# A change to a kernel

A Trainium2 kernel in raw Bass. Each change is traced through the code before it is run; then its result is given, and at the end why.

## The inputs

From the reference program:

~~~python
kernel_name = 'mk_seq_postln_d1_jaxref_r4_c37fb6'
~~~

The reference program's inputs, by name, type and shape:

~~~text
L0_attn_x: float32 [4, 2048, 256]
L0_attn_w_in: float32 [768, 256]
L0_attn_b_in: float32 [768]
L0_attn_w_out: float32 [256, 256]
L0_attn_b_out: float32 [256]
L0_attn_w1: float32 [1024, 256]
L0_attn_b1: float32 [1024]
L0_attn_w2: float32 [256, 1024]
L0_attn_b2: float32 [256]
L0_attn_ln1_g: float32 [256]
L0_attn_ln1_b: float32 [256]
L0_attn_ln2_g: float32 [256]
L0_attn_ln2_b: float32 [256]
L0_ffn_gate_W: float32 [8, 256]
L0_ffn_gate_b: float32 [8]
L0_ffn_wi_W: float32 [1024, 256]
L0_ffn_wi_b: float32 [1024]
L0_ffn_wo_W: float32 [256, 1024]
L0_ffn_wo_b: float32 [256]
L0_ffn_lora_A: float32 [8, 4, 256]
L0_ffn_lora_B: float32 [8, 1024, 4]
~~~

## The kernel

This version passes the check below. Parts that the changes do not touch are left out, as marked.

~~~python
from contextlib import ExitStack
import concourse.bass as bass
from concourse import mybir
F32 = mybir.dt.float32
F32R = mybir.dt.float32r
ALU = mybir.AluOpType
ACT = mybir.ActivationFunctionType
AX = mybir.AxisListType
P = 128
B, T, D = 4, 2048, 256
H, HD = 16, 16
STRIDE = 8
F = 1024
E, R = 8, 4
EPS = 1e-5
NT = T // P
KT = D // P
LAST = B - 1
FT = F // P
NQ = NT // STRIDE
QW = NQ * P
AT = 2
# ... lines 23 to 25 left out
CT = 4
# ... lines 27 to 29 left out
PR = 2 * HD
VW = HD + 1
HROWS = 3 * HD
SROWS = HROWS + 2
HALF = P // 2
UNITS = 2 * NQ
PIECES = T // 512
MPP = NQ * PIECES
# ... lines 38 to 54 stand in the diff
for _b in range(B):
    _beside = ([("F", _b - 1, 3)] if _b else []) + [("M", _b, 1)] + ([("M", _b - 1, 0)] if _b else []) + [("M", _b, 2), ("M", _b, 3)]
# ... lines 57 to 68 left out
def build_steps():
    steps = []
    put = steps.append
    pending = []
    def down(half):
        if len(pending) <= LAG:
            return
        i = pending[0]
        put(("dn", i, half))
        if half == 1:
            pending.pop(0)
            if i % FT == FT - 1:
                put(("sum", i // FT))
# ... lines 82 to 88 left out
    def piece(b, q, part):
# ... lines 90 to 105 left out
        else:
# ... lines 107 to 112 left out
            if q and q + XB - 1 < NA:
                put(("ldx", b, CHUNKS[q + XB - 1]))
    def pieces(b):
# ... lines 116 to 132 stand in the diff
    mine = [0]
    def mx(b):
        m = mine[0]
        if m < PAIRS * MPP:
            put(("mx", b, m // MPP, m % MPP))
            mine[0] += 1
            if m % MPP == MPP - 1:
                put(("ng", b, m // MPP))
# ... lines 141 to 161 stand in the diff
                extra.setdefault(j, []).extend(s)
# ... lines 163 to 219 stand in the diff
        def scores(s):
            put(("sc", b, s // KK, s % KK))
# ... lines 222 to 224 left out
        def weighted(s):
            if s >= 0:
                put(("at", b, s // KK, s % KK))
                if s % KK == KK - 1:
                    put(("or", b, s // KK))
# ... lines 230 to 243 stand in the diff
                put(("kld", b, p + 2))
# ... lines 245 to 254 left out
        def step(s):
            scores(s)
            maxima(s)
# ... lines 258 to 294 stand in the diff
        first, middle, third, last = blocks_of("tail", b)
        def items(k, extra, ended):
# ... lines 297 to 317 stand in the diff
            put(("dn", i, 0))
# ... lines 319 to 336 left out
        mine[0] = 0
# ... lines 338 to 344 left out
for _s in STEPS:
    _kinds[_s[0]] = _kinds.get(_s[0], 0) + 1
    assert _s not in COUNT, _s
    COUNT[_s] = _kinds[_s[0]]
def N(*step):
    return COUNT[step]
# ... lines 351 to 354 left out
for _s in STEPS:
    if _s[0] in ("l2a", "la"):
        LN[_s] = len(LN)
        LN_STEPS.append(_s)
NORMED, FINAL = {}, {}
# ... lines 360 to 371 stand in the diff
for _s in STEPS:
# ... lines 373 to 377 left out
    _banks = []
    if _w == "wt":
        _banks = [bank_of(_s[1])]
    elif _w in ALONE:
        _banks = [UP if _beside else OUT]
    elif _w == "pt":
        _banks = [IN]
    elif _w in ("pk", "pq"):
        _banks = [KQ]
# ... lines 387 to 393 stand in the diff
        _banks = [OUT]
    elif _w == "up" and _s[2] == 0:
        _banks = [UP]
    elif _w == "dn" and _s[1] % FT == 0:
        _banks = [DOWN + _s[2]]
    if _banks:
        BANK[_s] = _banks[0]
# ... lines 401 to 409 left out
for _s in STEPS:
# ... lines 411 to 424 left out
for _s in STEPS:
# ... lines 426 to 435 left out
for _s in STEPS:
    if _s[0] == "kld":
        _k = _s[2] % SLOTS
# ... lines 439 to 450 stand in the diff
    return g
# ... lines 452 to 461 stand in the diff
    with ctx:
        top = [nc.sbuf_base]
        def place(name, shape, dt, at=None):
# ... lines 465 to 468 left out
            if at is None:
                at = -(-top[0] // 32) * 32
# ... lines 471 to 479 left out
        wup_at = -(-top[0] // 32) * 32
# ... lines 481 to 483 left out
        ga = keep("ga", [P, KT, GW], F32R)
# ... lines 485 to 487 left out
        crow = keep("crow", [P, D])
# ... lines 489 to 492 left out
        cols = keep("cols", [P, 64])
# ... lines 494 to 503 left out
        mx = keep("mx", [P, 2, PIECES, UNITS])
# ... lines 505 to 508 left out
        turned_at = -(-top[0] // 32) * 32
        turned = [[keep(f"turned{i}{s}", [P, KT, CW], F32R) for s in "hl"] for i in range(2)]
        hid_at = -(-top[0] // 32) * 32
        hid = [[keep(f"hid{i}{s}", [P, CW], F32R) for s in "hl"] for i in range(RING)]
        rows_at = -(-top[0] // 32) * 32
# ... lines 514 to 516 left out
        us = keep("us", [P, CT, UROWS])
        gcopy = keep("gcopy", [P, CT, GW])
        uall = keep("uall", [P, CT, E + ER])
        pickm = keep("pickm", [P, CT])
        picke = keep("picke", [P, CT, E])
# ... lines 522 to 528 left out
        SLOT = 9216
        kslot = [place(f"kslot{i}", [P, T], F32R, r0 + SLOT * i)[0] for i in range(SLOTS)]
        qslot = [place(f"qslot{i}", [P, QW], F32R, r0 + SLOT * i + 8192)[0] for i in range(SLOTS)]
# ... lines 532 to 546 left out
        def stage(at, limit, *items):
            tiles = []
            for name, shape in items:
                t, at = place(name, shape, F32, at)
                tiles.append(t)
            assert at <= limit, (items, at, limit)
            return tiles
        half_at = turned_at + (hid_at - turned_at) // 2
        nwin, nwout = stage(turned_at, half_at, ("nwin", [P, 6, D]), ("nwout", [P, KT, D]))
        nw1, = stage(half_at, hid_at, ("nw1", [P, FT, D]))
        nw2, lnb, wof = stage(hid_at, rows_at, ("nw2", [P, KT, F]), ("lnb", [P, 2, D]), ("wof", [P, KT, D]))
        nwi, = stage(rows_at + 4 * CT * D, ust_at, ("nwi", [P, FT, D]))
        nlb, nga, lbs, wibc = stage(ust_at, gel_at, ("nlb", [P, E, FT, R]), ("nga", [E + ER, D]), ("lbs", [P, FT, UROWS]),
                                    ("wibc", [P, FT]))
        junk, cvb, boutr, vecs = stage(gel_at, m0, ("junk", [P, D]), ("cvb", [P, KT, P]), ("boutr", [P, D]), ("vecs", [18, P]))
        nwo, = stage(wup_at, turned_at, ("nwo", [P, KT, F]))
        ps = ctx.enter_context(nc.psum_tensor("ps", [P, 8, 512], F32))
        x1_d = nc.dram_tensor("x1_d", [B, P, NQ, STRIDE, D], F32, kind="Internal").ap()
        xs_d = nc.dram_tensor("xs_d", [B, P, NQ, STRIDE, D], F32, kind="Internal").ap()
        y_d = nc.dram_tensor("y_d", [B, P, NQ, STRIDE, D], F32, kind="Internal").ap()
# ... lines 567 to 569 left out
        G1, G2, BIN, B1C, BINS, B1S, QB = 0, 2, 4, 10, 18, 24, 32
        wload = [sem(f"wload{i}") for i in range(13)]
        vturn = sem("vturn")
        p_const, p_ident = sem("p_const"), sem("p_ident")
        d_setup, a_setup, pe_setup = sem("d_setup"), sem("a_setup"), sem("pe_setup")
# ... lines 575 to 591 left out
        vare_done, rstd_done, norm_done, final_done = sem("vare_done"), sem("rstd_done"), sem("norm_done"), sem("final_done")
# ... lines 593 to 597 left out
        maxmm_done, maxr_done, negm_done, negs_done = (
            sem("maxmm_done"), sem("maxr_done"), sem("negm_done"), sem("negs_done"))
# ... lines 600 to 608 left out
        up_done, act_done, hi_done, lo_done = sem("up_done"), sem("act_done"), sem("hi_done"), sem("lo_done")
        half_done, down_done, sum_done = sem("half_done"), sem("down_done"), sem("sum_done")
        gate_done, gatec_done, pick_done = sem("gate_done"), sem("gatec_done"), sem("pick_done")
        pickt_done, ust_done = sem("pickt_done"), sem("ust_done")
# ... lines 613 to 622 left out
        def _(sp):
# ... lines 624 to 647 left out
            def step(what, *a):
# ... lines 649 to 769 left out
                elif what == "fb":
                    h = a[0]
                    _, bb, n = BLOCKS[-1]
                    sp.wait_ge(fnorm_done, AT * (h + 1))
                    sp.dma_start(o_v[bb, :, h, 2 * n:2 * n + 2, :], rows[ROW_OF[len(BLOCKS) - 1]][:, 2 * h:2 * h + 2, :]).then_inc(fst, 16)
                elif what == "st":
                    w, bb, n = BLOCKS[a[0]]
# ... lines 777 to 783 stand in the diff
            for s in STEPS:
# ... lines 785 to 789 left out
        def _(pool):
# ... lines 791 to 793 left out
            for e in range(E):
                nc.gpsimd.memset(rank[:, e:e + 1], float(E - e)).then_inc(p_const, 1)
            pool.wait_ge(p_ident, 1)
            nc.gpsimd.affine_select(out=ident[:], in_=ident[:], compare_op=ALU.not_equal, fill=1.0, base=0,
                                    pattern=[[-1, P]], channel_multiplier=1).then_inc(p_ident, 1)
# ... lines 799 to 807 stand in the diff
                    nc.gpsimd.tensor_tensor(arstd[:, i, :], avare[:, i, :], mhalf[:, 0:AT], ALU.pow).then_inc(arstd_done, 1)
                elif what == "xc":
# ... lines 810 to 812 left out
                    if n > 4:
                        k, v = X1_STORE[(b, c)]
                        pool.wait_ge(x1st[k], v - 16)
# ... lines 816 to 821 stand in the diff
                    pool.wait_ge(anorm_done, AT * N("pb", b, c))
                    pool.wait_ge(xc_done, n)
                    if n == 1:
                        pool.wait_ge(wload[11], 16)
                    nc.gpsimd.tensor_tensor(x_c[:], x_c[:], brow[:, None, :].to_broadcast([P, AT, D]), ALU.add).then_inc(xb_done, 1)
# ... lines 827 to 846 left out
                elif what == "opj":
# ... lines 848 to 851 left out
                    nc.gpsimd.tensor_tensor(xg[:], xg[:], x1, ALU.add).then_inc(xsg_done, 1)
                elif what in ("l2a", "la"):
# ... lines 854 to 864 stand in the diff
                    h = a[0]
                    pool.wait_ge(fvare_done, h + 1)
                    nc.gpsimd.tensor_tensor(arstd[:, h, :], avare[:, h, :], mhalf[:, 0:AT], ALU.pow).then_inc(frstd_done, 1)
# ... lines 868 to 880 left out
        def _(act):
            def group(k):
                    what, i = SG[k]
                    at = bank_of(k)
                    act.wait_ge(pe_setup, k + 1)
# ... lines 886 to 892 stand in the diff
                        nc.scalar.activation(wa[0][:, i, 0:512], bank, ACT.Copy, scale=cols[:, G1 + i:G1 + i + 1]
                                             ).then_inc(a_setup, 1)
                    elif what == "vo":
                        nc.scalar.activation(wa[0][:, i, 512:1024], bank, ACT.Copy, scale=cols[:, G1 + i:G1 + i + 1]
                                             ).then_inc(a_setup, 1)
                    elif what in ("upM", "upF"):
                        kt, half = i // 2, i % 2
                        s = cols[:, G2 + kt:G2 + kt + 1] if what == "upM" else 1.0
                        nc.scalar.activation(wup[what[2]][0][:, kt, 512 * half:512 * half + 512], bank, ACT.Copy,
                                             scale=s).then_inc(a_setup, 1)
                    elif what in ("dnM", "dnF"):
                        nc.scalar.activation(wdn[what[2]][0][:, 2 * i:2 * i + 2, :].rearrange("p k d -> p (k d)"), bank,
                                             ACT.Copy).then_inc(a_setup, 1)
                    elif what == "ga":
                        act.wait_ge(p_const, 2 + E)
                        nc.scalar.activation(ga[:, :, 0:E + ER], ps[:, at, 0:2 * (E + ER)].rearrange(
                            "p (k n) -> p k n", k=KT), ACT.Copy).then_inc(a_setup, 1)
                    elif what == "bst":
# ... lines 911 to 919 stand in the diff
                    setup()
                elif what == "wt":
# ... lines 922 to 1023 left out
        def _(dve):
            chain = [0]
            def link(ins, hold=True):
                chain[0] += 1
                ins.then_inc(d_setup, 1)
                if hold:
                    dve.wait_ge(d_setup, chain[0])
            def setup():
# ... lines 1032 to 1036 left out
                dve.wait_ge(wload[0], 16)
                dve.wait_ge(wload[2], 32)
                for m in range(6):
# ... lines 1040 to 1062 stand in the diff
                def third(i):
                    return lbs[:, :, ER * i:ER * i + ER].rearrange("p m (e r) -> p m e r", r=R)
# ... lines 1065 to 1069 left out
            def group(k):
                what, i = SG[k]
                if what == "bst":
                    return
                dve.wait_ge(pe_setup, k + 1)
                dve.wait_ge(a_setup, casts(k))
                bank = ps[:, bank_of(k), :]
                if what == "crow":
                    link(nc.vector.tensor_tensor(crow[:], bank[:, 0:D], boutr[:], ALU.add), False)
                elif what == "wout":
                    link(nc.vector.tensor_tensor(wo[1][:].rearrange("p k d -> p (k d)"), bank,
                                                 wo[0][:].rearrange("p k d -> p (k d)"), ALU.subtract), False)
                elif what in ("qk", "vo"):
                    o = 0 if what == "qk" else 512
                    link(nc.vector.scalar_tensor_tensor(out=wa[1][:, i, o:o + 512], in0=bank, scalar=cols[:, G1 + i:G1 + i + 1],
                                                        in1=wa[0][:, i, o:o + 512], op0=ALU.mult, op1=ALU.subtract), False)
                elif what == "upM":
                    kt, o = i // 2, 512 * (i % 2)
                    link(nc.vector.scalar_tensor_tensor(out=wup["M"][1][:, kt, o:o + 512], in0=bank,
                                                        scalar=cols[:, G2 + kt:G2 + kt + 1], in1=wup["M"][0][:, kt, o:o + 512],
                                                        op0=ALU.mult, op1=ALU.subtract), False)
                elif what == "upF":
                    kt, o = i // 2, 512 * (i % 2)
                    link(nc.vector.tensor_tensor(wup["F"][1][:, kt, o:o + 512], bank, wup["F"][0][:, kt, o:o + 512],
                                                 ALU.subtract), False)
                elif what in ("dnM", "dnF"):
                    w = wdn[what[2]]
                    link(nc.vector.tensor_tensor(w[1][:, 2 * i:2 * i + 2, :].rearrange("p k d -> p (k d)"), bank,
                                                 w[0][:, 2 * i:2 * i + 2, :].rearrange("p k d -> p (k d)"), ALU.subtract), False)
                elif what == "ga":
                    link(nc.vector.tensor_tensor(
                        ga[:, :, E + ER:GW], bank[:, 0:GW].rearrange("p (k n) -> p k n", k=KT),
                        ga[:, :, 0:E + ER], ALU.subtract), False)
                    lora()
                assert chain[0] == lows(k), (k, chain[0], lows(k))
            def ln_a(k, y):
                j = k % 2
                for i in range(CT):
                    nc.vector.bn_stats(stats[:, j, i, :], y[:, i, :]).then_inc(stat_done, 1)
                dve.wait_ge(stat_done, CT * (k + 1))
# ... lines 1110 to 1116 stand in the diff
                    nc.vector.bn_aggr(mv[:, j, i, :], stats[:, j, i, :]).then_inc(aggr_done, 1)
                dve.wait_ge(aggr_done, CT * (k + 1))
                if k >= 2:
                    dve.wait_ge(rstd_done, k - 1)
                nc.vector.tensor_scalar(vare[:, j, :], mv[:, j, :, 1], EPS, None, ALU.add).then_inc(vare_done, 1)
            def ln_b(k, y):
                j = k % 2
                dve.wait_ge(rstd_done, k + 1)
                for i in range(CT):
                    nc.vector.tensor_scalar(y[:, i, :], y[:, i, :], mv[:, j, i, 0:1], rstd[:, j, i:i + 1],
                                            ALU.subtract, ALU.mult).then_inc(norm_done, 1)
            def pick(k, part):
                g = N("ga", k)
                if part == 0:
# ... lines 1131 to 1169 stand in the diff
                    i = (n - 1) % 2
# ... lines 1171 to 1216 left out
                elif what == "mx":
                    p, j = a[1:]
                    n = N("mx", *a)
                    g = N("ng", b, p)
                    dve.wait_ge(maxmm_done, n)
# ... lines 1222 to 1228 stand in the diff
                    dve.wait_ge(maxr_done, MPP * g)
# ... lines 1230 to 1236 left out
                    best = negm[:].rearrange("p (e t) -> p e t", e=2)
# ... lines 1238 to 1288 left out
                elif what == "tn":
                    k, part = a
# ... lines 1291 to 1293 left out
                elif what == "sum":
# ... lines 1295 to 1301 left out
                    for h in range(2):
                        dve.wait_ge(half_done if h == 0 else down_done, FT * (k + 1))
                        part = flat(y[:, 2 * h:2 * h + 2, :])
                        nc.vector.tensor_tensor(part, part, ps[:, DOWN + h, :], ALU.add).then_inc(sum_done, 1)
# ... lines 1306 to 1312 stand in the diff
                elif what == "fa":
# ... lines 1314 to 1328 left out
                elif what == "fb":
# ... lines 1330 to 1332 left out
                    for t in range(AT):
                        at = AT * h + t
# ... lines 1335 to 1339 left out
        def _(pe):
            mm = nc.tensor.matmul
            def three(o, l, r, start, stop):
                mm(o, l[0], r[0], start=start, stop=False, skip_group_check=True)
                mm(o, l[0], r[1], start=False, stop=False, skip_group_check=True)
# ... lines 1345 to 1351 stand in the diff
                        return nc.tensor.transpose(o[0:n, col:col + rows], src, ident[0:rows, 0:rows])
                    if what == "wout":
                        pe.wait_ge(wload[1], 16)
# ... lines 1355 to 1357 left out
                    elif what == "qk":
                        pe.wait_ge(wload[0], 16)
# ... lines 1360 to 1366 stand in the diff
                            last = mm(o[:, D:2 * D], nwin[:, 4 + m, P * i:P * i + P], wof[:, m, :], start=m == 0, stop=m == 1)
                    elif what == "crow":
                        pe.wait_ge(d_setup, CVB)
                        for m in range(KT):
                            last = mm(o[:, 0:D], cvb[:, m, :], wof[:, m, :], start=m == 0, stop=m == 1)
                    elif what in ("upM", "upF"):
                        pe.wait_ge(wload[4 if what == "upM" else 6], 16)
                        w = nw1 if what == "upM" else nwi
                        kt, half = i // 2, i % 2
# ... lines 1376 to 1392 left out
            def setup():
# ... lines 1394 to 1403 stand in the diff
                        pe.wait_ge(a_setup, casts(a[0]))
                        pe.wait_ge(d_setup, lows(a[0]))
# ... lines 1406 to 1439 left out
            def step(what, *a):
                b = a[0] if a else None
                if what == "setup":
                    setup()
# ... lines 1444 to 1449 stand in the diff
                if what == "pt":
                    n = N("pt", b, a[1])
                    pe.wait_ge(anorm_done, AT * n)
                    for k in range(KT):
                        for i in range(AT):
                            last = nc.tensor.transpose(ps[:, IN, AW * k + P * i:AW * k + P * i + P], xn[i][:, P * k:P * k + P], ident[:])
                    last.then_inc(ta_done, 1)
# ... lines 1457 to 1462 stand in the diff
                            last = three(ps[:, KQ, AW * m:AW * (m + 1)], [w[:, k, D + P * m:D + P * m + P] for w in wa],
                                         [h[:, k, :] for h in t], m == 0 and k == 0, k == KT - 1)
                    last.then_inc(kmm_done, 1)
# ... lines 1466 to 1471 stand in the diff
                                     [w[:, k, 2 * D:2 * D + n] for w in wa], k == 0, k == KT - 1)
# ... lines 1473 to 1481 left out
                elif what == "mx":
                    p, j = a[1:]
                    piece, t = j // NQ, j % NQ
                    if j == 0:
# ... lines 1486 to 1492 stand in the diff
                    pe.wait_ge(negs_done, 2 * N("ng", *a))
                    nc.tensor.transpose(ps[0:2 * UNITS, bank, 0:P], negs[:].rearrange("p e h t -> p (e h t)"), ident[:]
                                        ).then_inc(mturn_done, 1)
                elif what == "sc":
                    p, kk = a[1:]
                    if kk == 0:
                        pe.wait_ge(mcp, 32 * N("mt", b, p))
                    for i in range(2):
                        at = P * (2 * kk + i)
                        for e in range(2):
                            half = slice(HALF * e, HALF * e + SROWS)
# ... lines 1504 to 1506 left out
                elif what == "at":
                    p, kk = a[1:]
                    n = N("at", *a)
                    pe.wait_ge(exp_done, n)
                    for i in range(2):
                        for e in range(2):
                            v = ((2 * kk + i) * H + 2 * p + e) * VW
                            at = PR * (2 * i + e)
# ... lines 1515 to 1565 left out
                elif what == "pi":
# ... lines 1567 to 1569 left out
                    last.then_inc(pickt_done, 1)
                elif what == "up":
                    i, k = a
# ... lines 1573 to 1580 stand in the diff
                                 k == 0, w == "M" and k == KT - 1)
                    if w == "F" and k == KT - 1:
                        if f == 0:
                            pe.wait_ge(ust_done, N("pi", blk))
# ... lines 1585 to 1587 left out
                elif what == "dn":
                    i, h = a
                    blk, f = i // FT, i % FT
                    pe.wait_ge(lo_done, i + 1)
                    for j in range(2):
                        at = P * (2 * h + j)
# ... lines 1594 to 1616 left out
~~~

## The check

Each version is built for the chip and then run in the instruction-level simulator with its race detector on. The run must end, and the outputs must be finite and agree with the reference within bounds. A version can fail by a data race, a semaphore race, a deadlock, NaN or inf, wrong values, a read of memory that it has not written, or a refusal by the build. The simulator fills memory that was never written with NaN and refuses most reads of bytes that still belong to an earlier tile.

## Change 1, to the kernel above

~~~diff
--- before.py
+++ after.py
@@ -38,17 +38,16 @@
 KK = NT // 2
 STEPS_B = PAIRS * KK
 SLOTS = 3
-EARLY = 2 * MPP
 LEAD = MPP + MPP // 2
+EARLY = LEAD
 ER = E * R
 UROWS = 3 * ER + 2
 GW = 2 * (E + ER)
 LAG = 2
 RING = 3
 ROWS = 3
-PICKA, PICKB = 6, 6
-NPICK = PICKA + PICKB
-FIRST, MEND, GROUPS = 6, 14, 25
+NPICK = 12
+FIRST, BIAS_AT, MEND, GROUPS = 6, 10, 14, 25
 CHUNKS = [2, 3, 4, 5, 6, 7, 0, 1]
 PLACE = {c: q for q, c in enumerate(CHUNKS)}
 BLOCKS, PHASE = [], []
@@ -116,17 +115,20 @@
         return [(b, q, part) for q in range(NA) for part in range(3)]
     def out_chain(b):
         return [[("ot", b, PAIRS - 1)], [("ott", b)], [("opj", b)], [("stg", b)]]
-    def after(k, f):
+    def after(k, f, at):
         if k < 0:
             return
+        what = BLOCKS[k][0]
         if f == 2:
             put(("la", k))
-        elif f == 4:
+        if what == "M" and f == at:
             put(("lb", k))
-        elif f == 5:
+        if what == "F" and f in (3, 4):
+            put(("lf", k, f - 3))
+        if f == (at + 1 if what == "M" else 5):
             put(("st", k))
     def rows_in(k, f, at):
-        if f == 0 and BLOCKS[k][0] == "M":
+        if f == (3 if k == 1 else 0) and BLOCKS[k][0] == "M":
             put(("ld", k))
         if f == at and PHASE[k][0] != "tail" and k + 2 < len(BLOCKS) - 1 and BLOCKS[k + 2][0] == "F":
             put(("ld", k + 2))
@@ -141,21 +143,22 @@
     def projection(b):
         blocks = blocks_of("projection", b)
         todo = pieces(b)
-        extra = {}
-        first = 0
+        extra, weights = {}, {}
         if b == 0:
             k = blocks[0]
-            now = {0: (6, 7), 1: (8, 9), 2: (10,), 3: (11,), 4: (12,), 5: (13,)}
+            now = {0: (5, 6, 7), 1: (8, 9)}
             for j in range(9):
                 piece(*todo.pop(0))
                 for g in now.get(j, ()):
                     put(("wt", g))
-                for s in {5: [("l2a", k)], 6: [("l2b", k)], 7: [("tn", k, 0)], 8: [("tn", k, 1), ("pa", b, CHUNKS[4])]}.get(j, []):
+                for s in {5: [("l2a", k), ("bi", 0)], 6: [("l2b", k), ("bi", 1), ("tn", k, 0)], 7: [("tn", k, 1)],
+                          8: [("pa", b, CHUNKS[4])]}.get(j, []):
                     put(s)
-            for j in range(MEND, GROUPS):
-                extra[j - MEND] = [("wt", j)]
+            weights = {0: (10, 11), 1: (12, 13)}
+            for g in range(MEND, GROUPS):
+                weights[2 + g - MEND] = (g,)
             share = [3, 2, 3, 2, 3, 2]
-            early = LEAD
+            twos = (10, 12, 14, 16, 17, 19)
         else:
             k = blocks[1]
             for j, s in enumerate(out_chain(b - 1)):
@@ -163,57 +166,66 @@
             for j, s in {3: [("l2l", k)], 5: [("l2a", k)], 6: [("l2b", k)]}.items():
                 extra.setdefault(j, []).extend(s)
             share = [2] * 7 + [4] + [2] * 4
-            early = EARLY
+            twos = (16, 17, 24, 25, 32, 33)
         n = FT * len(blocks)
         ended = None
         for j in range(n):
             i = FT * blocks[0] + j
             k, f = i // FT, i % FT
-            ready = k + 1 if k + 1 < len(BLOCKS) else None
+            ready = k + 1
+            usual = BLOCKS[ready][0] if not (b and j < FT) else None
             now = [todo.pop(0) for _ in range(min(share[j] if j < len(share) else 0, len(todo)))]
             put(("up", i, 0))
             put(("up", i, 1))
             pending.append(i)
             if now:
                 piece(*now.pop(0))
+            for g in weights.get(j, ()):
+                put(("wt", g))
+            if usual == "F" and f == 7:
+                put(("pi", ready))
             down(0)
+            if usual == "M" and f == 7:
+                put(("tn", ready, 1))
+            if j == n - 1:
+                put(("sc", b, 0, 0))
+                mx(b)
             down(1)
             put(("ev", i))
             if b and j == 7:
-                put(("tn", k + 1, 0))
+                put(("tn", ready, 0))
             if now:
                 piece(*now.pop(0))
             if b and j == 7:
-                put(("tn", k + 1, 1))
+                put(("tn", ready, 1))
             while now:
                 piece(*now.pop(0))
-            after(k - 1, f)
-            rows_in(k, f, 7)
             for s in extra.get(j, []):
                 put(s)
+            if usual == "M":
+                for s in {0 if j >= FT else 2: [("l2l", ready)], 3: [("l2a", ready)], 4: [("l2b", ready)],
+                          6: [("tn", ready, 0)]}.get(f, []):
+                    put(s)
+            elif usual == "F":
+                for s in {2: [("tn", ready, 0)], 3: [("tn", ready, 1), ("xw", ready)], 4: [("ga", ready)],
+                          5: [("pick", ready, 0), ("pick", ready, 1)], 6: [("pick", ready, 2), ("pick", ready, 3)]}.get(f, []):
+                    put(s)
+            after(k - 1, f, 5)
+            rows_in(k, f, 7)
             if ended is None and not todo:
                 ended = j
             if ended is not None:
                 if j == ended + 1:
                     put(("stx", b, CHUNKS[-1]))
-                if j in (ended + 2, ended + 4, ended + 6):
-                    put(("kld", b, (j - ended) // 2 - 1))
-                d = j - ended - 5
-                if d >= 0 and (mine[0] < early) and (d % 3 != 2 or n - j <= early - mine[0]):
+                if j in (ended + 2, ended + 4, ended + 10):
+                    put(("kld", b, (ended + 2, ended + 4, ended + 10).index(j)))
+                if j in twos:
+                    mx(b)
                     mx(b)
                 if j == n - 4:
                     put(("mt", b, 0))
                     put(("mtd", b, 0))
-            if not (b and j < FT):
-                if BLOCKS[ready][0] == "M":
-                    for s in {0 if j >= FT else 2: [("l2l", ready)], 3: [("l2a", ready)], 5: [("l2b", ready)], 6: [("tn", ready, 0)],
-                              7: [("tn", ready, 1)]}.get(f, []):
-                        put(s)
-                else:
-                    for s in {3: [("tn", ready, 0)], 4: [("tn", ready, 1), ("xw", ready)], 5: [("ga", ready)],
-                              6: [("pick", ready, 0), ("pick", ready, 1)], 7: [("pi", ready)]}.get(f, []):
-                        put(s)
-        assert mine[0] == early, mine
+        assert mine[0] == EARLY + 1, mine
     def attention(b):
         blocks = blocks_of("attention", b)
         n = FT * len(blocks)
@@ -230,14 +242,16 @@
         alone = []
         def turns(s):
             p, kk = s // KK, s % KK
-            if p and kk == (1 if len(blocks) == 2 else 3):
+            if p and kk == 1:
                 alone.append([("ot", b, p - 1)])
             if kk == 4 and p + 1 < PAIRS:
                 alone.insert(0, [("mt", b, p + 1), ("mtd", b, p + 1)])
-        def turned_out(s, hook):
-            if alone and (alone[0][0][0] == "mt" or len(blocks) == 2 or s % KK in (0, 7) or not hook):
+        def turned_out(s, taken):
+            if alone and (alone[0][0][0] == "mt" or len(blocks) == 2 or s % KK in (0, 7) or not taken):
                 for one in alone.pop(0):
                     put(one)
+                return True
+            return taken
         def moves(s):
             p, kk = s // KK, s % KK
             if kk == 1 and p and p + 2 < PAIRS:
@@ -258,37 +272,46 @@
             weighted(s - 1)
             turns(s)
             moves(s)
-        s, hook = 0, []
-        ahead = 2 if len(blocks) == 2 else 0
+        s, hook = 1, []
+        places = [(0, 2, 4, 7)] * 2 if len(blocks) == 2 else [(0, 2, 3, 7), (0, 1, 3, 7), (1, 2, 4, 7)]
         for quarter in range(4 * n):
+            ahead = min(2, quarter // 2) if len(blocks) == 2 else 0
             while s < STEPS_B and s * 4 * n <= (quarter + ahead) * STEPS_B:
                 step(s)
                 s += 1
             i, part = FT * blocks[0] + quarter // 4, quarter % 4
             k, f = i // FT, i % FT
             ready = k + 1
+            at = places[k - blocks[0]]
             if part == 0:
                 put(("up", i, 0))
             elif part == 1:
                 put(("up", i, 1))
                 pending.append(i)
-                after(k - 1, f)
+                after(k - 1, f, 4)
                 rows_in(k, f, 6)
+                if f == at[2] + 1:
+                    put(("pick", ready, 1))
+                if f == at[2] + 2:
+                    put(("pick", ready, 3))
             elif part == 2:
                 down(0)
-                hook = {0: [("tn", ready, 0)], 2: [("tn", ready, 1), ("xw", ready)], 4: [("ga", ready)], 7: [("pi", ready)]}.get(f, [])
+                hook = dict(zip(at, ([("tn", ready, 0)], [("tn", ready, 1), ("xw", ready)], [("ga", ready)], [("pi", ready)]))).get(f, [])
+                taken = bool(hook)
+                if hook and hook[0][0] == "pi" and alone and alone[0][0][0] == "mt":
+                    turned_out(s, False)
                 for one in hook:
                     put(one)
                 if not hook:
-                    turned_out(s, hook)
+                    taken = turned_out(s, False)
             else:
                 put(("ev", i))
-                turned_out(s, hook)
+                turned_out(s, taken)
                 down(1)
-                if f == 4:
+                if f == at[2]:
                     put(("pick", ready, 0))
-                if f == 5:
-                    put(("pick", ready, 1))
+                if f == at[2] + 1:
+                    put(("pick", ready, 2))
         assert s == STEPS_B and not alone
         weighted(STEPS_B - 1)
     def tail(b):
@@ -297,21 +320,29 @@
             for f in range(FT):
                 i = FT * k + f
                 put(("up", i, 0))
-                put(("up", i, 1))
                 pending.append(i)
-                down(0)
-                down(1)
+                if f == 0 and BLOCKS[k][0] == "F" and k != first:
+                    down(0)
+                    put(("pi", k))
+                    put(("up", i, 1))
+                    down(1)
+                else:
+                    put(("up", i, 1))
+                    down(0)
+                    if k == first and f == 7:
+                        put(("tn", k + 1, 1))
+                    down(1)
                 put(("ev", i))
-                after(ended, f)
                 for s in extra.get(f, []):
                     put(s)
+                after(ended, f, 4)
         chain = out_chain(b)
         items(first, {0: [("l2l", middle)] + chain[0], 1: chain[1], 2: chain[2], 3: chain[3], 4: [("l2a", middle)],
-                      5: [("ld", middle), ("l2b", middle)], 6: [("tn", middle, 0)], 7: [("tn", middle, 1)]}, first - 1)
+                      5: [("ld", middle), ("l2b", middle)], 6: [("tn", middle, 0)]}, first - 1)
         items(middle, {0: [("ld", third)], 3: [("tn", third, 0)], 4: [("tn", third, 1), ("xw", third)], 5: [("ga", third)],
-                       6: [("pick", third, 0), ("pick", third, 1)], 7: [("pi", third)]}, first)
-        items(third, {2: [("la", middle)], 4: [("lb", middle)], 5: [("tn", last, 0)], 6: [("tn", last, 1), ("xw", last), ("ga", last)],
-                      7: [("pick", last, 0), ("pick", last, 1), ("pi", last)]}, -1)
+                       6: [("pick", third, 0), ("pick", third, 1)], 7: [("pick", third, 2), ("pick", third, 3)]}, first)
+        items(third, {1: [("la", middle)], 3: [("lb", middle)], 4: [("tn", last, 0)], 5: [("tn", last, 1), ("xw", last)],
+                      6: [("ga", last), ("pick", last, 0), ("pick", last, 1)], 7: [("pick", last, 2), ("pick", last, 3)]}, -1)
         items(last, {}, third)
         while pending:
             i = pending.pop(0)
@@ -360,12 +391,16 @@
 for _s in STEPS:
     if _s[0] == "l2b" or (_s[0] == "lb" and BLOCKS[_s[1]][0] == "M"):
         NORMED[_s] = CT * (len(NORMED) + 1)
-    elif _s[0] == "lb":
-        FINAL[_s] = CT * (len(FINAL) + 1)
+    elif _s[0] == "lf":
+        FINAL[_s[1:]] = AT * (len(FINAL) + 1)
 IN, MX, OUT, UP, DOWN, KQ = 3, 2, 4, 5, 6, 2
 ALONE = ("tn", "ga", "pi", "mt", "ot", "ott", "opj")
 def bank_of(k):
-    return k if k < FIRST else OUT + k % 4 if k < MEND else OUT
+    if k < FIRST:
+        return (2, 0, 1, 3, 4, 5)[k]
+    if k < MEND:
+        return OUT + k % 4 if k < BIAS_AT else DOWN + k % 2
+    return OUT
 BANK, EARLIER = {}, {}
 _latest = {}
 _beside = False
@@ -387,7 +422,8 @@
     elif _w == "pv":
         _banks = [_s[3]]
     elif _w == "mx":
-        _banks = [MX, MX + 1]
+        _at = 0 if _s[2] * MPP + _s[3] < EARLY and _s[3] % 2 else MX
+        _banks = [_at, _at + 1]
     elif _w == "sc":
         _banks = [0, 1]
     elif _w == "at" and _s[3] == 0:
@@ -439,12 +475,10 @@
         KCP[_k] += 96 if _s[2] < SLOTS else 64
         KCP_AT[_s[1:]] = KCP[_k]
 KCP = [_n // B for _n in KCP]
-COLS, CVB = 2, 11
-BIAS_AT = 10
-A_FIRST, A_SETUP = 6, 25
+COLS, BIN_DONE, CVB = 2, 9, 16
+A_SETUP = 25
 def setup_groups():
-    g = [("wout", 0)]
-    g += [("qk", k) for k in range(KT)] + [("vo", k) for k in range(KT)] + [("crow", 0)]
+    g = [("qk", k) for k in range(KT)] + [("wout", 0)] + [("vo", k) for k in range(KT)] + [("crow", 0)]
     g += [("upM", i) for i in range(4)] + [("dnM", i) for i in range(4)]
     g += [("dnF", i) for i in range(4)] + [("upF", i) for i in range(4)]
     g += [("ga", 0), ("bst", 0), ("bst", 1)]
@@ -452,10 +486,13 @@
 SG = setup_groups()
 assert len(SG) == GROUPS
 def casts(k):
-    return k + 2 - (k >= 5)
+    return k + 1 + (2 <= k < 5)
 def lows(k):
-    return CVB + 1 + min(k + 1, GROUPS - 2) + 9 * (k >= BIAS_AT) + 5 * (k >= GROUPS - 3)
-D_FIRST, D_SETUP = lows(FIRST - 1), lows(GROUPS - 1)
+    if k < FIRST:
+        return BIN_DONE + (1, 2, 5, 3, 4, 9)[k]
+    return D_FIRST + min(k, GROUPS - 3) - FIRST + 1 + 9 * (k >= BIAS_AT) + 5 * (k >= GROUPS - 3)
+D_FIRST = lows(FIRST - 1)
+D_SETUP = lows(GROUPS - 1)
 def attention_ffn_kernel(nc, x, w_in, b_in, w_out, b_out, w1, b1, w2, b2, ln1_g, ln1_b, ln2_g, ln2_b,
                          gate_W, gate_b, wi_W, wi_b, wo_W, wo_b, lora_A, lora_B, out):
     ctx = ExitStack()
@@ -777,7 +814,7 @@
                     if w == "M":
                         sp.wait_ge(norm_done, NORMED[("lb", a[0])])
                     else:
-                        sp.wait_ge(final_done, FINAL[("lb", a[0])])
+                        sp.wait_ge(final_done, FINAL[(a[0], 1)])
                     k, _ = ROW_STORE[a[0]]
                     dst = y_d if w == "M" else o_v
                     sp.dma_start(dst[bb, :, :, 2 * n:2 * n + 2, :], tiles_of(rows[k][:])).then_inc(rst[k], 16)
@@ -799,9 +836,7 @@
             pool.wait_ge(p_const, 2 + E)
             def step(what, *a):
                 b = a[0] if a else None
-                if what == "setup":
-                    pool.wait_ge(d_setup, D_FIRST)
-                elif what == "pa":
+                if what == "pa":
                     n = N("pa", b, a[1])
                     i = (n - 1) % 2
                     pool.wait_ge(avare_done, n)
@@ -816,6 +851,8 @@
                         pool.wait_ge(xs_done, n - 2)
                     k, v = XLOAD[(b, c)]
                     pool.wait_ge(xld[k], v)
+                    if n == 1:
+                        pool.wait_ge(d_setup, D_FIRST)
                     x1 = tiles_of(x1in[:])[:, :, c % 2, :] if at_first(b, c) else x1o[(n - 1) % 2][:]
                     nc.gpsimd.tensor_tensor(x1, x_c[:], crow[:, None, :].to_broadcast([P, AT, D]), ALU.add
                                             ).then_inc(xc_done, 1)
@@ -854,11 +891,11 @@
                     k = LN[(what, a[0])]
                     pool.wait_ge(vare_done, k + 1)
                     nc.gpsimd.tensor_tensor(rstd[:, k % 2, :], vare[:, k % 2, :], mhalf[:], ALU.pow).then_inc(rstd_done, 1)
-                elif what == "lb" and BLOCKS[a[0]][0] == "F":
+                elif what == "lf":
                     k = LN[("la", a[0])]
                     pool.wait_ge(rstd_done, k + 1)
                     y = rows[ROW_OF[a[0]]]
-                    for i in range(CT):
+                    for i in range(AT * a[1], AT * a[1] + AT):
                         nc.gpsimd.tensor_scalar(y[:, i, :], y[:, i, :], mv[:, k % 2, i, 0:1], rstd[:, k % 2, i:i + 1],
                                                 ALU.subtract, ALU.mult).then_inc(final_done, 1)
                 elif what == "fa":
@@ -886,7 +923,7 @@
                     bank = ps[:, at, :]
                     if what == "wout":
                         nc.scalar.activation(wof[:].rearrange("p k d -> p (k d)"), bank, ACT.Copy).then_inc(a_setup, 1)
-                        act.wait_ge(a_setup, 1)
+                        act.wait_ge(a_setup, casts(k) - 1)
                         nc.scalar.activation(wo[0][:].rearrange("p k d -> p (k d)"), bank, ACT.Copy).then_inc(a_setup, 1)
                     elif what == "qk":
                         act.wait_ge(d_setup, COLS)
@@ -911,9 +948,9 @@
                         nc.scalar.activation(bst[:].rearrange("u (p m) -> u m p", m=FT)[:, 4 * i:4 * i + 4, :],
                                              ps[0:UROWS, at, :].rearrange("u (m p) -> u m p", p=P), ACT.Copy).then_inc(a_setup, 1)
             def setup():
-                for k in range(FIRST):
+                for k in range(FIRST - 1):
                     group(k)
-                act.wait_ge(d_setup, D_FIRST)
+                act.wait_ge(d_setup, BIN_DONE)
             def step(what, *a):
                 b = a[0] if a else None
                 if what == "setup":
@@ -1040,23 +1077,23 @@
                     link(nc.vector.tensor_tensor_reduce(out=junk[:], in0=nwin[:, m, :], in1=lnb[:, 0, :], scale=1.0, scalar=0.0,
                                                         op0=ALU.mult, op1=ALU.add, accum_out=cols[:, BINS + m:BINS + m + 1]))
                 link(nc.vector.tensor_tensor(cols[:, BIN:BIN + 6], cols[:, BIN:BIN + 6], cols[:, BINS:BINS + 6], ALU.add))
+                assert chain[0] == BIN_DONE
+                for k in (0, 1, 3, 4, 2):
+                    group(k)
                 dve.wait_ge(p_const, 2 + E)
                 for k in range(KT):
                     link(nc.vector.tensor_scalar(cvb[:, k, :], vals[:, 0:P], cols[:, BIN + 4 + k:BIN + 5 + k], None, ALU.mult))
                 assert chain[0] == CVB
                 link(nc.vector.tensor_scalar(cols[:, QB:QB + KT], cols[:, BIN:BIN + KT], float(HD) ** -0.5, None, ALU.mult))
-                for k in range(FIRST):
-                    group(k)
-                assert chain[0] == D_FIRST
-                dve.wait_ge(d_setup, D_FIRST)
-                dve.wait_ge(a_setup, A_FIRST)
-            def biases():
-                dve.wait_ge(wload[4], 16)
-                dve.wait_ge(wload[10], 16)
-                for m in range(FT):
+            def biases(half):
+                if half == 0:
+                    dve.wait_ge(wload[4], 16)
+                    dve.wait_ge(wload[10], 16)
+                for m in range(4 * half, 4 * half + 4):
                     link(nc.vector.tensor_tensor_reduce(out=junk[:], in0=nw1[:, m, :], in1=lnb[:, 1, :], scale=1.0, scalar=0.0,
                                                         op0=ALU.mult, op1=ALU.add, accum_out=cols[:, B1S + m:B1S + m + 1]))
-                link(nc.vector.tensor_tensor(cols[:, B1C:B1C + FT], cols[:, B1C:B1C + FT], cols[:, B1S:B1S + FT], ALU.add))
+                if half == 1:
+                    link(nc.vector.tensor_tensor(cols[:, B1C:B1C + FT], cols[:, B1C:B1C + FT], cols[:, B1S:B1S + FT], ALU.add))
             def lora():
                 dve.wait_ge(wload[9], 32)
                 src = nlb[:].rearrange("p e m r -> p m e r")
@@ -1110,7 +1147,7 @@
                 if k >= 2:
                     what, blk = LN_STEPS[k - 2]
                     if what == "la" and BLOCKS[blk][0] == "F":
-                        dve.wait_ge(final_done, FINAL[("lb", blk)])
+                        dve.wait_ge(final_done, FINAL[(blk, 1)])
                     else:
                         dve.wait_ge(norm_done, NORMED[("l2b" if what == "l2a" else "lb", blk)])
                 for i in range(CT):
@@ -1131,39 +1168,40 @@
                     dve.wait_ge(gatec_done, g)
                     if g == 1:
                         dve.wait_ge(wload[12], 32)
-                steps = [NPICK * (g - 1) + PICKA * part]
+                steps = [NPICK * (g - 1) + NPICK // 4 * part]
                 def then(ins, steps=steps):
                     ins.then_inc(pick_done, 1)
                     steps[0] = steps[0] + 1
                     dve.wait_ge(pick_done, steps[0])
-                logits = uall[:, :, 0:E]
+                logits, u2 = uall[:, :, 0:E], uall[:, :, E:]
                 top_of = pickm[:, :, None].to_broadcast([P, CT, E])
                 if part == 0:
                     then(nc.vector.tensor_tensor(uall[:], gcopy[:, :, 0:E + ER], gcopy[:, :, E + ER:GW], ALU.add))
                     then(nc.vector.tensor_tensor(logits, logits, gateb[:, None, :].to_broadcast([P, CT, E]), ALU.add))
                     then(nc.vector.tensor_reduce(pickm[:], logits, AX.X, ALU.max))
+                elif part == 1:
                     then(nc.vector.tensor_tensor(picke[:], logits, top_of, ALU.is_equal))
                     then(nc.vector.tensor_tensor(picke[:], picke[:], rank[:, None, :].to_broadcast([P, CT, E]), ALU.mult))
                     then(nc.vector.tensor_reduce(pickm[:], picke[:], AX.X, ALU.max))
-                    return
-                then(nc.vector.tensor_tensor(picke[:], picke[:], top_of, ALU.is_equal))
-                u4 = uall[:, :, E:].rearrange("p t (e r) -> p t e r", r=R)
-                then(nc.vector.tensor_tensor(u4, u4, picke[:, :, :, None].to_broadcast([P, CT, E, R]), ALU.mult))
-                u2 = uall[:, :, E:]
-                if g > 1:
-                    dve.wait_ge(pickt_done, g - 1)
-                then(nc.vector.tensor_copy(us[:, :, 0:ER].bitcast(F32R), u2))
-                then(nc.vector.tensor_tensor(us[:, :, ER:2 * ER].bitcast(F32R), u2, us[:, :, 0:ER], ALU.subtract))
-                then(nc.vector.tensor_copy(us[:, :, 2 * ER:3 * ER], us[:, :, 0:ER]))
-                then(nc.vector.memset(us[:, :, 3 * ER:], 1.0))
+                elif part == 2:
+                    then(nc.vector.tensor_tensor(picke[:], picke[:], top_of, ALU.is_equal))
+                    u4 = u2.rearrange("p t (e r) -> p t e r", r=R)
+                    then(nc.vector.tensor_tensor(u4, u4, picke[:, :, :, None].to_broadcast([P, CT, E, R]), ALU.mult))
+                    if g > 1:
+                        dve.wait_ge(pickt_done, g - 1)
+                    then(nc.vector.tensor_copy(us[:, :, 0:ER].bitcast(F32R), u2))
+                else:
+                    then(nc.vector.tensor_tensor(us[:, :, ER:2 * ER].bitcast(F32R), u2, us[:, :, 0:ER], ALU.subtract))
+                    then(nc.vector.tensor_copy(us[:, :, 2 * ER:3 * ER], us[:, :, 0:ER]))
+                    then(nc.vector.memset(us[:, :, 3 * ER:], 1.0))
             def step(what, *a):
                 b = a[0] if a else None
                 if what == "setup":
                     setup()
                 elif what == "wt":
-                    if b == BIAS_AT:
-                        biases()
                     group(b)
+                elif what == "bi":
+                    biases(b)
                 elif what == "pa":
                     c = a[1]
                     n = N("pa", b, c)
@@ -1222,7 +1260,8 @@
                     if j == 0 and g > 2:
                         dve.wait_ge(negm_done, g - 2)
                     best = mx[:, p % 2, j // NQ, :].rearrange("p (e t) -> p e t", e=2)
-                    nc.vector.tensor_reduce(best[:, :, j % NQ], ps[:, MX:MX + 2, :], AX.X, ALU.max).then_inc(maxr_done, 1)
+                    at = BANK[(what, *a)]
+                    nc.vector.tensor_reduce(best[:, :, j % NQ], ps[:, at:at + 2, :], AX.X, ALU.max).then_inc(maxr_done, 1)
                 elif what == "ng":
                     p = a[1]
                     g = N("ng", b, p)
@@ -1306,7 +1345,7 @@
                     dve.wait_ge(sum_done, 2 * (k + 1))
                 elif what == "la":
                     ln_a(LN[("la", *a)], rows[ROW_OF[a[0]]])
-                elif what == "lb" and BLOCKS[a[0]][0] == "M":
+                elif what == "lb":
                     ln_b(LN[("la", *a)], rows[ROW_OF[a[0]]])
                 elif what == "pick":
                     pick(*a)
@@ -1345,7 +1384,7 @@
                 return mm(o, l[1], r[0], start=False, stop=stop, skip_group_check=True)
             def group(k):
                     what, i = SG[k]
-                    if k == IN:
+                    if bank_of(k) == IN:
                         pe.wait_ge(tal_done, 1)
                     o = ps[:, bank_of(k), :]
                     def turn(col, src, rows=P, n=P):
@@ -1360,7 +1399,7 @@
                         for m in range(4):
                             last = turn(P * m, nwin[:, m, P * i:P * i + P])
                     elif what == "vo":
-                        pe.wait_ge(a_setup, 1)
+                        pe.wait_ge(a_setup, casts(2) - 1)
                         for m in range(2):
                             turn(P * m, nwin[:, 4 + m, P * i:P * i + P])
                         for m in range(2):
@@ -1394,10 +1433,8 @@
                 pe.wait_ge(wload[3], 64)
                 pe.wait_ge(p_ident, 2)
                 nc.tensor.transpose(ps[:, 7, 0:18], vecs[:], ident[0:18, 0:18]).then_inc(vturn, 1)
-                for k in range(FIRST):
+                for k in range(FIRST - 1):
                     group(k)
-                pe.wait_ge(a_setup, A_FIRST)
-                pe.wait_ge(d_setup, D_FIRST)
             def bank_free(*s):
                 for what, *a in EARLIER.get(s, []):
                     if what == "wt":
@@ -1444,6 +1481,8 @@
                     return
                 bank_free(what, *a)
                 if what == "wt":
+                    if FIRST <= b < BIAS_AT and bank_of(b) < FIRST:
+                        pe.wait_ge(d_setup, lows(bank_of(b)))
                     group(b)
                     return
                 bank = BANK.get((what, *a))
@@ -1457,6 +1496,9 @@
                 elif what == "pk":
                     n = N("pk", b, a[1])
                     t = xt[(n - 1) % 2]
+                    if n == 1:
+                        pe.wait_ge(a_setup, casts(1))
+                        pe.wait_ge(d_setup, lows(1))
                     pe.wait_ge(tal_done, n)
                     for m in range(KT):
                         for k in range(KT):
@@ -1466,6 +1508,9 @@
                 elif what == "pv":
                     c, i = a[1:]
                     t = xt[(N("pk", b, c) - 1) % 2]
+                    if N("pv", b, c, i) == 1:
+                        pe.wait_ge(a_setup, casts(4))
+                        pe.wait_ge(d_setup, lows(2))
                     n = 2 * D if c else D
                     for k in range(KT):
                         last = three(ps[:, i, 0:n], [h[:, k, P * i:P * i + P] for h in t],
@@ -1486,7 +1531,7 @@
                         pe.wait_ge(kcp[p % SLOTS], KCP_AT[(b, p)])
                     for e in range(2):
                         half = slice(HALF * e, HALF * e + HROWS)
-                        last = mm(ps[:, MX + e, :], qslot[p % SLOTS][half, P * t:P * t + P],
+                        last = mm(ps[:, bank + e, :], qslot[p % SLOTS][half, P * t:P * t + P],
                                   kslot[p % SLOTS][half, 512 * piece:512 * piece + 512], start=True, stop=True)
                     last.then_inc(maxmm_done, 1)
                 elif what == "mt":
@@ -1573,8 +1618,8 @@
                     blk, f = i // FT, i % FT
                     w = BLOCKS[blk][0]
                     if a == (0, 0):
-                        pe.wait_ge(a_setup, casts(MEND - 1))
-                        pe.wait_ge(d_setup, lows(MEND - 1))
+                        pe.wait_ge(a_setup, casts(BIAS_AT - 1))
+                        pe.wait_ge(d_setup, lows(BIAS_AT - 1))
                     if f == 0:
                         pe.wait_ge(turnl_done, N("tn", blk, k))
                     last = three(ps[:, UP, :], [t[:, k, P * f:P * f + P] for t in wup[w]], [t[:, k, :] for t in turned[blk % 2]],
~~~

### Trace

1. Hunks in order.
- Constants: `EARLY = LEAD` (24 → 12 maxima), `NPICK = 12` in four parts, `BIAS_AT = 10`.
- `after`: `lb` at `at`, `lf` halves for F blocks, `st` later. `rows_in`: `ld` of block 1 at f 3.
- `projection`: groups 5 to 9 go in the prologue, biases become `bi` steps, groups 10 to 13 and 14 to 24 go in the main loop; `twos`, `pi`, `tn`, `pick` move.
- `attention`, `tail`: hook places, `pick` quarters and `pi` move.
- `FINAL`: AT per `lf` half. `bank_of`: 2,0,1,3,4,5 for groups 0 to 5, banks 6/7 for 10 to 13. `mx` banks 0/1 or 2/3.
- `SG` order, `casts`, `lows`, `BIN_DONE`.
- SP, Pool, ACT, DVE and PE: setup runs five groups, the end-of-setup waits of Pool, DVE and PE go and ACT's is lowered, local waits are added; the first `up` waits for group 9, no longer 13.

2. Do the counts agree?
- ACT: qk0 1, qk1 2, wout 3 and 4, vo0 5, vo1 6, crow none, group 6 7. `casts` = `k + 1 + (2 <= k < 5)` gives 1,2,4,5,6,6,7, and 25 at group 24 = `A_SETUP`.
- DVE: `COLS` = 2, 6 reductions and an add make 9. Groups 0,1,3,4,2 give 10,11,12,13,14. The cvb pair makes 16 = `CVB`, QB 17, crow 18. `BIN_DONE + (1, 2, 5, 3, 4, 9)[k]` matches.
- Groups 6 to 9 reach 22, the two `bi` steps 31, group 10 is 32; `lows(10)` = 18+5+9 = 32. The counts close.

3. PE lost the waits on `A_FIRST` and `D_FIRST`. What takes their place?
- First `pk`: `casts(1)`, `lows(1)` cover the q/k weights and bank 2.
- First `pv`: `casts(4)`, `lows(2)` = 14 cover groups 0 to 4, hence banks 0 and 1.
- Group 8 enters bank 4 behind `lows(4)` = 13; group 9 enters bank 5 behind `lows(5)` = 18. Group 7 in bank 7 follows crow's wait on `CVB`, after the vector columns were read.
- These banks are covered. Whether the second `pt` in bank 3 comes before the first `pv` lies in `piece`, which is left out.

4. ACT now waits only for `BIN_DONE` = 9, while QB is increment 17. Could ACT read QB early? Its reader is left out. `n = 2 * D if c else D` suggests that chunk 0 holds the queries, and it is seventh in `CHUNKS`. By then ACT has passed group 9's `pe_setup`, which PE raised behind `lows(5)` = 18. No fault shows.

5. Pool: the first `xc` waits for `D_FIRST` = 18, raised by DVE at `wt 5`. A cycle would need DVE to wait on a later Pool step before `wt 5`; that order is in left-out lines and is not guessed.

6. Staging memory, since groups 10 to 13 moved behind the first `up`. `nw2, lnb, wof` are placed by `stage(hid_at, rows_at, ...)`, over `hid`.
- `nw2` [P, 2, 1024] F32: bytes 0 to 8191 from `hid_at`. `lnb`: 8192 to 10239. `wof`: 10240 to 12287.
- `hid` tiles have CW columns; with CT = 4 row tiles CW is 512, 2048 bytes each, in the order 0h, 0l, 1h, 1l, 2h, 2l: 12288 bytes in all, exactly the staged sum.
- So `nw2[:, 0, :]` (4096 bytes) is `hid[0]` high and low, and `nw2[:, 1, :]` is `hid[1]`.
- `lnb` is last read by `bi` and `wof` by crow, both in the prologue.

7. Who reads `nw2`? The dnM groups, 10 to 13: they build `wdn["M"]` two f-chunks at a time (`w[1][:, 2 * i:2 * i + 2, :]`), and `nw2` has the [KT, F] shape for it. The PE lines for dnM are left out, but no other staged tensor fits: `nw1` feeds upM, `nwi` upF, and `nwo` is the second [KT, F] tensor, for dnF. With contiguous f, groups 12 and 13 read columns 512 to 1023 of each row block, bytes 2048 to 4095 of `hid[0]`: its low tile. With f strided by FT, they read columns spread over all of it. The low tile is hit either way.

8. Before the change: `now` had `2: (10,), 3: (11,), 4: (12,), 5: (13,)`, in the prologue, and PE's first `up` waited for `casts(MEND - 1)` and `lows(MEND - 1)`. No hidden value existed until all of dnM was converted, so every `nw2` read preceded any `hid` write. Both protections are gone.

9. After, by hand, b = 0:
- j = 0: `up 0 0`, `up 0 1`, a piece, `wt 10`, `wt 11`, `down` (nothing with LAG 2), `ev 0`.
- j = 1: `up 1 0`, `up 1 1`, a piece, `wt 12`, `wt 13`, `ev 1`.
- The first block is M, as `l2b` and dnM for it show. `ev 0` produces the high and low tiles (`hi_done`, `lo_done`; `dn 0` waits for `lo_done` 1), naturally in ring slot 0.

10. Does something hold the slot 0 write until groups 12 and 13 are read?
- The engines that do `ev 0` have passed group 11, so pe_setup 12 covers the reads of groups 10 and 11.
- Groups 12 and 13 come after `ev 0` in every engine's program. A wait in `ev 0` for pe_setup 14 would have to be in lines the diff does not touch, and those had no need of it.
- PE, in the other direction: `up 1 0` needs the UP bank, so at most it waits for the activation of item 0 to have read it. `wt 12` in bank 6 waits for group 10's conversions. Neither waits for the low tile, and waiting would only make PE read overwritten weights.
So the write of `hid[0]` low and PE's read of `nw2` are unordered: a race. If the write lands first, `wdn["M"]` chunks 4 to 7 are built from activations, giving wrong values too.

11. Could the ring start elsewhere, saving it? The slot expression is left out; a start at slot 2 would cover only `lnb` and `wof`, already free, and `ev 1` follows group 13. Nothing printed suggests such an offset.

12. Remaining places.
- `lf`: halves add AT each; `FINAL[(blk, 1)]` is the total after four tiles, and `st` and the reuse wait use it.
- `pick`: 3+3+3+3 = 12, and the `pickt_done` wait precedes the first write to `us`.
- `mx`: PE and DVE both use `BANK`. Six pairs plus one make 13 = `EARLY + 1`, and `sc b 0 0` is issued once because attention starts at s = 1.

13. Weighing. Counts, picks, maxima and bank waits hold where visible. The fault met first is the early hidden write over `nw2`, still to be read by groups 12 and 13, with no semaphore between. The forecast is a data race in SBUF; wrong down-projection weights would follow from it.

Verdict before the run: it fails with a data race (chance of passing: 17 in 100).

### Result

The version failed with a data race.

~~~text
RaceCondition: Single-core race (core 0)
READ(nw2_143) without proper synchronization with prior op WRITE(hid0l_91) which is Pool instruction #33, but this READ is only synchronized with Pool instructions through #32.
Prior Instruction I-1266 :  PL TensorTensor wait:S[hi_done]>=1 out=[dt.float32r@hid0l_91_set:[[512, 128], [1, 512]]] in=[dt.float32@gel0_105_set:[[512, 128], [1, 512]], dt.float32r@hid0h_90_set:[[512, 128], [1, 512]]] op=AluOpType.subtract  update:S[lo_done]++1
Current Instruction I-9091 :  PE Matmult wait:S[wload5]>=16 out=[dt.float32@ps_set+3072:[[4096, 128], [1, 128]]] in=[dt.float32@ident_63_set:[[128, 128], [1, 128]], dt.float32@nw2_143_set+512:[[2048, 128], [1, 128]]] start_tensor_calc=True stop_tensor_calc=True is_transpose=True tile_size=(128, 128) tile_position=(0, 0) 
~~~

## Trying a fix

Steps 6 to 10 found it: Pool's write of `hid0l_91` after `hi_done` 1 meets PE's `nw2_143` read at +512, group 12 (PSUM +3072, bank 6). Groups 12 and 13 must precede `ev 0`; their j = 1 entry is the fault, so a new semaphore is unnecessary.

~~~diff
--- before.py
+++ after.py
@@ -155,5 +155,5 @@
                           8: [("pa", b, CHUNKS[4])]}.get(j, []):
                     put(s)
-            weights = {0: (10, 11), 1: (12, 13)}
+            weights = {0: (10, 11, 12, 13)}
             for g in range(MEND, GROUPS):
                 weights[2 + g - MEND] = (g,)
~~~

ACT and DVE now convert group 13, behind `pe_setup` 14, before `ev 0`; if the activation or the high half runs there, as is likely, `hi_done` carries that order to Pool. Group order, banks, `casts` and `lows` stay. Groups 12 and 13 still wait for the conversions of 10 and 11, which need nothing later. Remaining risk: left-out lines, or a later fault among the moved maxima, picks and stores that this race hid. Chance of passing: 74 in 100.

The patched version passed the check.

The run confirms that issuing groups 12 and 13 before `ev 0` cures the fault in the simulator; the patched version was not run on a chip. `nw2` still lies over `hid`, but is now read first. The patch gives up only the spread of `wt 12` and `wt 13` into j = 1. That `hi_done` carries the order to Pool rests on left-out `ev` lines, as the try's "likely" admits.

## Why change 1 failed

A staging tensor may share bytes with a working buffer only while every read of the shared bytes is ordered before the first working write to them; `stage(hid_at, rows_at, ...)` sets up that sharing and adds no wait. Earlier, `now` placed groups 10 to 13 in the prologue, and the first `up` waited for `casts(MEND - 1)` and `lows(MEND - 1)`. Change 1 put groups 12 and 13 behind `ev 0` and lowered that wait to `BIAS_AT - 1`, so nothing ordered Pool's write of the low tile after PE's read.

A chip has the same hazard: the Trainium skill's architecture page says engines run independently and unsynchronised access to the same memory is a real hazard. Down-projection weights could then be built from activations (not run).

The trace in hindsight. The forecast of the trace was right. Steps 6 to 10 decided it: the byte layout, the move of groups 12 and 13 behind `ev 0`, and the absence of a wait.

Step 1 is false in "24 → 12 maxima": MPP is 2 * 4 = 8, so the old `EARLY = 2 * MPP` was 16; the new 12 is right.

Step 7 inferred the reader of `nw2` and step 11 the starting ring slot from left-out lines; the message settles both, with contiguous columns and item 0 in the first slot. Step 10 likewise rested on unseen `ev` and `bank_free` lines. Its premise that the engines of `ev 0` have passed group 11 is not shown for Pool, the writer: the Pool lines printed have no `wt` branch. Steps 3, 4 and 5 left doubts on unseen lines; the patched version keeps those lines and shows no such fault in the simulator.

To carry over. When setup work is moved past the first main-loop step, list every staging tensor it still reads, compute the bytes it shares with working buffers, and check that program order and waits together put the first working write to those bytes after the last such read.
